# Setting up the row-position table and other constants for the expert blocks on the vector engine

A Trainium2 kernel in raw Bass, reviewed for correctness before it was run.

## The reference

~~~python
import numpy as np
import jax
import jax.numpy as jnp
def _softmax(x, axis=-1):
    return jax.nn.softmax(x, axis=axis)
def _gelu(x):
    return jax.nn.gelu(x, approximate=True)
def _silu(x):
    return jax.nn.silu(x)
def _sigmoid(x):
    return jax.nn.sigmoid(x)
def _layernorm(x, axis=-1, eps=1e-05):
    m = jnp.mean(x, axis=axis, keepdims=True)
    v = jnp.var(x, axis=axis, keepdims=True)
    return (x - m) / jnp.sqrt(v + eps)
def _scatter_add(tgt, idx, src, axis=0):
    return tgt.at[idx].add(src)
def _segment_sum(src, seg, n):
    return jax.ops.segment_sum(src, seg, n)
kernel_name = 'mk_sandwich_d2_jaxref_r8_1e046e'
def setup_inputs(seed: int=0):
    np.random.seed(seed)
    _w = jnp.asarray
    def _L0_attn_setup():
        import jax, jax.numpy as jnp
        import numpy as np
        D_MODEL = 256
        NHEAD = 32
        N_KV = 8
        HEAD_DIM = D_MODEL // NHEAD
        EPS = 1e-05
        def weight_quant(w):
            scale = jnp.maximum(jnp.mean(jnp.abs(w)), EPS)
            return jax.lax.stop_gradient(jnp.sign(w) * scale - w) + w
        def bitlinear(x, w):
            return x @ weight_quant(w).T
        key = jax.random.key(seed)
        k1, k2, k3, k4, k5 = jax.random.split(key, 5)
        B, S = (2, 256)
        return {'x': jax.random.normal(k1, (B, S, D_MODEL), dtype=jnp.float32), 'wq': jax.random.normal(k2, (D_MODEL, D_MODEL), dtype=jnp.float32) * 0.02, 'wk': jax.random.normal(k3, (N_KV * HEAD_DIM, D_MODEL), dtype=jnp.float32) * 0.02, 'wv': jax.random.normal(k4, (N_KV * HEAD_DIM, D_MODEL), dtype=jnp.float32) * 0.02, 'wo': jax.random.normal(k5, (D_MODEL, D_MODEL), dtype=jnp.float32) * 0.02}
    _L0_attn_in = _L0_attn_setup()
    def _L0_ffn_setup():
        import jax, jax.numpy as jnp
        import numpy as np
        B, S, D, H = (4, 256, 256, 1024)
        def fwht(x):
            orig_shape = x.shape
            n = orig_shape[-1]
            x = x.reshape(-1, n)
            h = 1
            while h < n:
                xb = x.reshape(-1, n // (2 * h), 2, h)
                a = xb[:, :, 0, :]
                b = xb[:, :, 1, :]
                x = jnp.stack([a + b, a - b], axis=2).reshape(-1, n)
                h *= 2
            scale = jnp.asarray(1.0 / np.sqrt(n), dtype=x.dtype)
            return (x * scale).reshape(orig_shape)
        key = jax.random.key(seed)
        kx, k1, k2, k3 = jax.random.split(key, 4)
        x = jax.random.normal(kx, (B, S, D), dtype=jnp.float32)
        W1 = jax.random.normal(k1, (H, D), dtype=jnp.float32) * (1.0 / np.sqrt(D))
        W2 = jax.random.normal(k2, (D, H), dtype=jnp.float32) * (1.0 / np.sqrt(H))
        W3 = jax.random.normal(k3, (H, D), dtype=jnp.float32) * (1.0 / np.sqrt(D))
        return {'x': x, 'W1': W1, 'W2': W2, 'W3': W3}
    _L0_ffn_in = _L0_ffn_setup()
    def _L1_attn_setup():
        import jax, jax.numpy as jnp
        import numpy as np
        B, T, D = (4, 512, 256)
        W_SCALE = 0.02
        key = jax.random.key(seed)
        ks = jax.random.split(key, 10)
        x = jax.random.normal(ks[0], (B, T, D), dtype=jnp.float32)
        Wk = jax.random.normal(ks[1], (D, D), dtype=jnp.float32) * W_SCALE
        Wv = jax.random.normal(ks[2], (D, D), dtype=jnp.float32) * W_SCALE
        Wr = jax.random.normal(ks[3], (D, D), dtype=jnp.float32) * W_SCALE
        Wo = jax.random.normal(ks[4], (D, D), dtype=jnp.float32) * W_SCALE
        bk = jnp.zeros((D,), jnp.float32)
        bv = jnp.zeros((D,), jnp.float32)
        br = jnp.zeros((D,), jnp.float32)
        bo = jnp.zeros((D,), jnp.float32)
        tmk = jax.random.uniform(ks[5], (D,), dtype=jnp.float32)
        tmv = jax.random.uniform(ks[6], (D,), dtype=jnp.float32)
        tmr = jax.random.uniform(ks[7], (D,), dtype=jnp.float32)
        u = jax.random.normal(ks[8], (D,), dtype=jnp.float32) * 0.1
        w = jax.random.uniform(ks[9], (D,), dtype=jnp.float32)
        return {'x': x, 'Wk': Wk, 'bk': bk, 'Wv': Wv, 'bv': bv, 'Wr': Wr, 'br': br, 'Wo': Wo, 'bo': bo, 'tmk': tmk, 'tmv': tmv, 'tmr': tmr, 'u': u, 'w': w}
    _L1_attn_in = _L1_attn_setup()
    def _L1_ffn_setup():
        import jax, jax.numpy as jnp
        import numpy as np
        H = 256
        F = 96
        E = 32
        K = 4
        SF = 704
        B, S = (1, 256)
        def _moe_forward(x, gate_w, wg, wu, wd, sg, su, sd, seg):
            T = x.shape[0]
            logits = x @ gate_w
            probs = jax.nn.softmax(logits, axis=-1)
            topw, topi = jax.lax.top_k(probs, K)
            topw = topw / jnp.sum(topw, axis=-1, keepdims=True)
            combine = jnp.zeros((T, E), x.dtype).at[jnp.arange(T)[:, None], topi].set(topw)
            def body(acc, ew):
                wg_e, wu_e, wd_e, c_e = ew
                h = jax.nn.silu(x @ wg_e) * (x @ wu_e)
                return (acc + c_e[:, None] * (h @ wd_e), None)
            out, _ = jax.lax.scan(body, jnp.zeros_like(x), (wg, wu, wd, combine.T))
            shared = jax.nn.silu(x @ sg) * (x @ su) @ sd
            out = out + jax.nn.sigmoid(x @ seg) * shared
            return out
        key = jax.random.key(seed)
        ks = jax.random.split(key, 9)
        rn = lambda k, sh, sc: jax.random.normal(k, sh, jnp.float32) * sc
        return {'hidden_states': rn(ks[0], (B, S, H), 1.0), 'gate_w': rn(ks[1], (H, E), 0.02), 'wg': rn(ks[2], (E, H, F), H ** (-0.5)), 'wu': rn(ks[3], (E, H, F), H ** (-0.5)), 'wd': rn(ks[4], (E, F, H), F ** (-0.5)), 'sg': rn(ks[5], (H, SF), H ** (-0.5)), 'su': rn(ks[6], (H, SF), H ** (-0.5)), 'sd': rn(ks[7], (SF, H), SF ** (-0.5)), 'seg': rn(ks[8], (H, 1), H ** (-0.5))}
    _L1_ffn_in = _L1_ffn_setup()
    _d = {'L0_attn_x': _L0_attn_in['x'], 'L0_attn_wq': _L0_attn_in['wq'], 'L0_attn_wk': _L0_attn_in['wk'], 'L0_attn_wv': _L0_attn_in['wv'], 'L0_attn_wo': _L0_attn_in['wo'], 'L0_ffn_W1': _L0_ffn_in['W1'], 'L0_ffn_W2': _L0_ffn_in['W2'], 'L0_ffn_W3': _L0_ffn_in['W3'], 'L1_attn_Wk': _L1_attn_in['Wk'], 'L1_attn_bk': _L1_attn_in['bk'], 'L1_attn_Wv': _L1_attn_in['Wv'], 'L1_attn_bv': _L1_attn_in['bv'], 'L1_attn_Wr': _L1_attn_in['Wr'], 'L1_attn_br': _L1_attn_in['br'], 'L1_attn_Wo': _L1_attn_in['Wo'], 'L1_attn_bo': _L1_attn_in['bo'], 'L1_attn_tmk': _L1_attn_in['tmk'], 'L1_attn_tmv': _L1_attn_in['tmv'], 'L1_attn_tmr': _L1_attn_in['tmr'], 'L1_attn_u': _L1_attn_in['u'], 'L1_attn_w': _L1_attn_in['w'], 'L1_ffn_gate_w': _L1_ffn_in['gate_w'], 'L1_ffn_wg': _L1_ffn_in['wg'], 'L1_ffn_wu': _L1_ffn_in['wu'], 'L1_ffn_wd': _L1_ffn_in['wd'], 'L1_ffn_sg': _L1_ffn_in['sg'], 'L1_ffn_su': _L1_ffn_in['su'], 'L1_ffn_sd': _L1_ffn_in['sd'], 'L1_ffn_seg': _L1_ffn_in['seg']}
    _x0 = _d['L0_attn_x']
    _d['L0_attn_x'] = jax.random.normal(jax.random.fold_in(jax.random.key(seed), 1), (2, 512, 256), dtype=_x0.dtype)
    del _x0
    return _d
def reference(L0_attn_x, L0_attn_wq, L0_attn_wk, L0_attn_wv, L0_attn_wo, L0_ffn_W1, L0_ffn_W2, L0_ffn_W3, L1_attn_Wk, L1_attn_bk, L1_attn_Wv, L1_attn_bv, L1_attn_Wr, L1_attn_br, L1_attn_Wo, L1_attn_bo, L1_attn_tmk, L1_attn_tmv, L1_attn_tmr, L1_attn_u, L1_attn_w, L1_ffn_gate_w, L1_ffn_wg, L1_ffn_wu, L1_ffn_wd, L1_ffn_sg, L1_ffn_su, L1_ffn_sd, L1_ffn_seg):
    def _L0_attn_ref(x, wq, wk, wv, wo):
        import jax, jax.numpy as jnp
        import numpy as np
        D_MODEL = 256
        NHEAD = 32
        N_KV = 8
        HEAD_DIM = D_MODEL // NHEAD
        EPS = 1e-05
        def weight_quant(w):
            scale = jnp.maximum(jnp.mean(jnp.abs(w)), EPS)
            return jax.lax.stop_gradient(jnp.sign(w) * scale - w) + w
        def bitlinear(x, w):
            return x @ weight_quant(w).T
        B, S, _ = x.shape
        G = NHEAD // N_KV
        q = bitlinear(x, wq).reshape(B, S, N_KV, G, HEAD_DIM)
        k = bitlinear(x, wk).reshape(B, S, N_KV, HEAD_DIM)
        v = bitlinear(x, wv).reshape(B, S, N_KV, HEAD_DIM)
        sm_scale = 1.0 / jnp.sqrt(jnp.asarray(HEAD_DIM, dtype=x.dtype))
        scores = jnp.einsum('bskgd,btkd->bkgst', q, k) * sm_scale
        causal = jnp.tril(jnp.ones((S, S), dtype=bool))
        scores = jnp.where(causal, scores, jnp.asarray(-jnp.inf, dtype=scores.dtype))
        probs = jax.nn.softmax(scores, axis=-1)
        out = jnp.einsum('bkgst,btkd->bskgd', probs, v)
        out = out.reshape(B, S, D_MODEL)
        return bitlinear(out, wo)
    def _L0_ffn_ref(x, W1, W2, W3):
        import jax, jax.numpy as jnp
        import numpy as np
        B, S, D, H = (4, 256, 256, 1024)
        def fwht(x):
            orig_shape = x.shape
            n = orig_shape[-1]
            x = x.reshape(-1, n)
            h = 1
            while h < n:
                xb = x.reshape(-1, n // (2 * h), 2, h)
                a = xb[:, :, 0, :]
                b = xb[:, :, 1, :]
                x = jnp.stack([a + b, a - b], axis=2).reshape(-1, n)
                h *= 2
            scale = jnp.asarray(1.0 / np.sqrt(n), dtype=x.dtype)
            return (x * scale).reshape(orig_shape)
        up_gate = jnp.einsum('bsd,hd->bsh', x, W1)
        up_lin = jnp.einsum('bsd,hd->bsh', x, W3)
        hidden = jax.nn.silu(up_gate) * up_lin
        hidden = fwht(hidden)
        out = jnp.einsum('bsh,dh->bsd', hidden, W2)
        return out
    def _L1_attn_ref(x, Wk, bk, Wv, bv, Wr, br, Wo, bo, tmk, tmv, tmr, u, w):
        import jax, jax.numpy as jnp
        import numpy as np
        B, T, D = (4, 512, 256)
        W_SCALE = 0.02
        xs = jnp.pad(x, ((0, 0), (1, 0), (0, 0)))[:, :-1]
        k = x * tmk + xs * (1.0 - tmk)
        v = x * tmv + xs * (1.0 - tmv)
        r = jax.nn.silu(x * tmr + xs * (1.0 - tmr))
        k = jnp.einsum('btd,ed->bte', k, Wk) + bk
        v = jnp.einsum('btd,ed->bte', v, Wv) + bv
        r = jnp.einsum('btd,ed->bte', r, Wr) + br
        def step(carry, kv_t):
            a, b = carry
            k_t, v_t = kv_t
            t = jnp.maximum(u + k_t, w)
            e1 = jnp.exp(-w - t)
            e2 = jnp.exp(u + k_t - t)
            a = e1 * a + e2 * v_t
            b = e1 * b + e2
            return ((a, b), a / b)
        a0 = jnp.zeros((x.shape[0], x.shape[2]), x.dtype)
        b0 = jnp.zeros_like(a0)
        _, wkv = jax.lax.scan(step, (a0, b0), (k.transpose(1, 0, 2), v.transpose(1, 0, 2)))
        wkv = wkv.transpose(1, 0, 2)
        return jnp.einsum('btd,ed->bte', wkv * r, Wo) + bo
    def _L1_ffn_ref(hidden_states, gate_w, wg, wu, wd, sg, su, sd, seg):
        import jax, jax.numpy as jnp
        import numpy as np
        H = 256
        F = 96
        E = 32
        K = 4
        SF = 704
        B, S = (1, 256)
        def _moe_forward(x, gate_w, wg, wu, wd, sg, su, sd, seg):
            T = x.shape[0]
            logits = x @ gate_w
            probs = jax.nn.softmax(logits, axis=-1)
            topw, topi = jax.lax.top_k(probs, K)
            topw = topw / jnp.sum(topw, axis=-1, keepdims=True)
            combine = jnp.zeros((T, E), x.dtype).at[jnp.arange(T)[:, None], topi].set(topw)
            def body(acc, ew):
                wg_e, wu_e, wd_e, c_e = ew
                h = jax.nn.silu(x @ wg_e) * (x @ wu_e)
                return (acc + c_e[:, None] * (h @ wd_e), None)
            out, _ = jax.lax.scan(body, jnp.zeros_like(x), (wg, wu, wd, combine.T))
            shared = jax.nn.silu(x @ sg) * (x @ su) @ sd
            out = out + jax.nn.sigmoid(x @ seg) * shared
            return out
        b, s, h = hidden_states.shape
        x = hidden_states.reshape(-1, h)
        out = _moe_forward(x, gate_w, wg, wu, wd, sg, su, sd, seg)
        return out.reshape(b, s, h)
    x = L0_attn_x
    x = x + _layernorm(_L0_attn_ref(_layernorm(x, axis=-1), L0_attn_wq, L0_attn_wk, L0_attn_wv, L0_attn_wo), axis=-1)
    x = x + _layernorm(_L0_ffn_ref(_layernorm(x, axis=-1), L0_ffn_W1, L0_ffn_W2, L0_ffn_W3), axis=-1)
    x = x + _layernorm(_L1_attn_ref(_layernorm(x, axis=-1), L1_attn_Wk, L1_attn_bk, L1_attn_Wv, L1_attn_bv, L1_attn_Wr, L1_attn_br, L1_attn_Wo, L1_attn_bo, L1_attn_tmk, L1_attn_tmv, L1_attn_tmr, L1_attn_u, L1_attn_w), axis=-1)
    x = x + _layernorm(_L1_ffn_ref(_layernorm(x, axis=-1), L1_ffn_gate_w, L1_ffn_wg, L1_ffn_wu, L1_ffn_wd, L1_ffn_sg, L1_ffn_su, L1_ffn_sd, L1_ffn_seg), axis=-1)
    return x
_drawn_inputs = setup_inputs
def setup_inputs(seed=0):
    import zlib
    import numpy as np
    out = dict(_drawn_inputs(seed))
    spreads = {'L1_attn_bk': (0.0, 0.693),
     'L1_attn_bv': (0.0, 0.1),
     'L1_attn_br': (0.0, 0.1),
     'L1_attn_bo': (0.0, 0.1)}
    factors = {'L1_attn_tmk': 4.343, 'L1_attn_u': 6.038}
    for name, (base, spread) in spreads.items():
        noise = np.random.default_rng([zlib.crc32(name.encode()), seed]).standard_normal(out[name].shape)
        drawn = base * np.exp(spread * noise) if base else spread * noise
        out[name] = jnp.asarray(drawn.astype(out[name].dtype))
    for name, factor in factors.items():
        out[name] = (out[name] * factor).astype(out[name].dtype)
    return out
~~~

## The kernel before

This version failed with a data race:

~~~text
RaceCondition: Single-core race (core 0)
WRITE(placf_151) without proper synchronization with prior op WRITE(placf_151) which is DVE instruction #406, but this WRITE is only synchronized with DVE instructions through #399.
Prior Instruction I-2197 : DVE TensorScalarPtr out=[dt.float32@placf_151_set+3072:[[48, 64], [1, 48]]] in=[dt.int32@placi_150_set+6192:[[96, 64], [1, 48]], -64] op0=AluOpType.add reverse0=False op1=AluOpType.bypass reverse1=False apply_transpose=False is_tensor_scalar_addr=False is_scalar_tensor_tensor=False is_tensor_tensor_scan=False negate_second_output=False  update:S[vector_order]++1
Current Instruction I-2198 : DVE TensorScalarPtr out=[dt.float32@placf_151_set+3074:[[48, 64], [3, 16]]] in=[dt.int32@placi_150_set+6144:[[96, 64], [1, 16]], 5056] op0=AluOpType.add reverse0=False op1=AluOpType.bypass reverse1=False apply_transpose=False is_tensor_scalar_addr=False is_scalar_tensor_tensor=False is_tensor_tensor_scan=False negate_second_output=False  update:S[vector_order]++1
~~~

Parts that the change does not touch are left out, as marked.

~~~python
from contextlib import ExitStack, contextmanager
import numpy as np
import concourse.bass as bass
from concourse import mybir
F32 = mybir.dt.float32
F32R = mybir.dt.float32r
BF16 = mybir.dt.bfloat16
U32 = mybir.dt.uint32
I32 = mybir.dt.int32
ALU = mybir.AluOpType
ACT = mybir.ActivationFunctionType
AX = mybir.AxisListType
P = 128
D = 256
DC = D // P
B, T = 2, 512
N = B * T
TILES = N // P
TPB = T // P
NKV, GQ, HD = 8, 4, 8
NG = B * NKV
HID = 1024
HC = HID // P
E, TOPK, F, SF = 32, 4, 96, 704
MC = -(-(E * F + SF) // P)
RW = 34
FIRST_SHARED = E * F // P
SHARED = MC - FIRST_SHARED
HB = P // 2
LIMITS = N // HB - 1
FREE = N * TOPK // HB
BLOCKS = (E + FREE) // 2
TRIOS = BLOCKS // 3
XW = D + 12
XR, YR = 4, 4
NOWHERE = float(1 << 20)
QRING, KP, MAX_AT = 4, 32, 33
TMR, TMK, TMV, UK, WD, BK, BV, BR = range(8)
MIXES = (TMK, TMV, TMR)
LN_EPS = 1e-5
QUANT_EPS = 1e-5
MASKED = -1e30
class Chain:
    def __init__(self, eng, sem):
        self.eng, self.sem, self.n, self.off = eng, sem, 0, 0
    def step(self, ins):
        ins.then_inc(self.sem, 1)
        self.n += 1
        return ins
    def settle(self):
        self.eng.wait_ge(self.sem, self.off + self.n)
# ... lines 52 to 62 left out
def sandwich_kernel(nc, x, consts, wq, wk, wv, wo, w1, w3, w2, mix_w, vecs, bo, route_w, moe_w,
                    select, out):
    ctx = ExitStack()
    with ctx:
        def sem(name):
            return ctx.enter_context(nc.semaphore(name))
        at = [(nc.sbuf_base + 31) // 32 * 32]
        SIZE = {F32: 4, F32R: 4, BF16: 2, U32: 4, I32: 4}
        def sb(name, shape, dt):
# ... lines 72 to 74 left out
            assert at[0] <= nc.sbuf_usable_end, (name, at[0])
            return t
        xa = sb("xa", [P, TILES, D], F32)
        xb = sb("xb", [P, TILES, D], F32)
# ... lines 79 to 113 left out
        def place(start, *wanted):
            at[0] = start
            made = [sb(*w) for w in wanted]
            return made, at[0]
        region = at[0]
        ahead = 4 * DC * HID * 4
# ... lines 120 to 167 left out
        (nb0, nb1, in0, in1, ex0, jump, lim0, own, onesE, pos, late, destf, dest), end = place(
# ... lines 169 to 172 left out
            ("destf", [P, TPB, TOPK], F32), ("dest", [P, TILES, TOPK], U32))
        (idn, placi, placf, thri, thr, blki, blk, blkA, blkB, etab, ids), end = place(
            end, ("idn", [P, TILES, TOPK], I32), ("placi", [P, 2 * BLOCKS], I32),
            ("placf", [P, BLOCKS], F32),
            ("thri", [P, LIMITS], I32), ("thr", [P, LIMITS], F32), ("blki", [P, 1], I32),
            ("blk", [P, 1], F32), ("blkA", [P, E], F32), ("blkB", [P, 4], F32),
# ... lines 179 to 205 left out
        def chunk(c, part):
            return schunk0[:, 0, part, :] if c == 0 else schunks[:, c - 1, part, :]
        ps = ctx.enter_context(nc.psum_tensor("ps", [P, 8, 512], F32))
        q_dram = nc.dram_tensor("q_parts_scratch", (2, D, N), F32).ap()
        k_dram = nc.dram_tensor("k_parts_scratch", (2, 2 * NKV * HD, N), F32).ap()
        m_dram = nc.dram_tensor("max_parts_scratch", (NG, 2, 4, T), F32).ap()
        x_sorted = nc.dram_tensor("x_sorted_scratch", (BLOCKS * P, XW), F32).ap()
        y_slots = nc.dram_tensor("y_slots_scratch", (N * TOPK, D), F32).ap()
# ... lines 214 to 346 left out
        ROWS = [(3, 0, 1), (3, 1, 1), (2, 0, 1), (2, 1, 1), (1, 0, 2), (0, 0, 2)]
        COLS = [[(0, 0, 0)], [(0, 1, 0)], [(1, 0, 0), (3, 0, 384)], [(1, 1, 0), (3, 1, 384)],
                [(2, 0, 0), (2, 1, 256)]]
        WHERE = {(t, 2 * hp + rg): (2 * p + rg, c)
                 for p, pieces in enumerate(COLS) for t, hp, c in pieces for rg in range(2)}
        RU, CU, QD = len(ROWS), len(COLS), 96
        SLOTS = NG + 4
        FIRST, PAIRS = 4, 4
        MT_AT, DIV_AT, OC_AT = 0, 0, 9
        ORDER = (("cols", 0), ("rows", 2), ("values", 0), ("cols", 1), ("rows", 3), ("cols", 2),
# ... lines 357 to 361 left out
        def lane(rg, rows):
            return slice(64 * rg, 64 * rg + rows)
        def col_unit(g, u):
            return 4 + (2 * CU * g + u) % 3
        def has(n, lag):
            return 0 <= n - lag < NG
        def col_bank(turn, b, k):
            return k if b == 0 and turn < 2 else 4 + 2 * b + k
        TURNS = {(0, 0): 0, (1, 0): 1, (0, 1): 2, (1, 1): 3, (3, 0): 4, (3, 1): 5}
        ALL_TURNS = {(0, 0): 0, (1, 0): 1, (0, 1): 2, (1, 1): 3, (2, 0): 4, (2, 1): 5,
                     (3, 0): 6, (3, 1): 7}
        NORMS = [(0, 0), (0, 1), (1, 0), (1, 1), (2, 0), (2, 1), (3, 0), (3, 1)]
        POWERS = [(0, 0, 0), (0, 0, 1), (0, 1, 0), (0, 1, 1), (1, 0, 0), (1, 0, 1), (2, 0, 0),
                  (1, 1, 0), (1, 1, 1), (2, 0, 1), (2, 1, 0), (2, 1, 1), (3, 0, 0), (3, 1, 0)]
        SCAN_STEPS = [(0, 0), (1, 0), (0, 1), (0, 2), (0, 3), (1, 1), (0, 4), (1, 2), (1, 3),
                      (1, 4)]
        def z_bank(part, b):
            return 2 if part == 0 and b == 0 else 4 if part == 3 else 4 + 2 * b
        def z_tile(part, b, t):
            return ps[:, z_bank(part, b) + t // 2, (t % 2) * D:(t % 2 + 1) * D]
        def half(n):
            return slice(HB * n, HB * (n + 1))
        def own_expert(i):
            return None if i % 3 == 2 else i // 3 * 2 + i % 3
        def first_rows(i):
            own = own_expert(i)
            return E * HB + i * HB, (E + BLOCKS + i // 3) * HB if own is None else own * HB
        block = ctx.enter_context(nc.Block())
        @block.sync
        def _(sp):
# ... lines 392 to 521 left out
            for i in range(BLOCKS):
# ... lines 523 to 525 left out
                for n, first in enumerate(first_rows(i)):
                    sp.dma_start(xblk[half(n), i % XR, :], x_sorted[first:first + HB, :])\
                        .then_inc(xb_in[i % XR], 16)
            for r in range(YR):
# ... lines 530 to 541 left out
        def _(pool):
# ... lines 543 to 555 left out
            pool.dma_start(hide_cols[:], consts[:, P:2 * P]).then_inc(s_constb, 16)
            for half in range(2):
                here, there = slice(64 * half, 64 * half + 64), slice(64 - 64 * half, P - 64 * half)
                pool.dma_start(swapped[here, :], consts[there, 0:P]).then_inc(s_constb, 16)
                pool.dma_start(hide_swap[here, :], consts[there, P:2 * P]).then_inc(s_constb, 16)
# ... lines 561 to 656 left out
            pool.iota(idn[:, :, :], [[P * TOPK, TILES], [1, TOPK]], base=0,
                      channel_multiplier=TOPK).then_inc(s_const2, 1)
            pool.iota(placi[:, 0:BLOCKS], [[HB, BLOCKS]], base=0, channel_multiplier=1)\
                .then_inc(s_const2, 1)
            pool.iota(placi[:, BLOCKS:2 * BLOCKS].rearrange("p (g m) -> p g m", m=3),
                      [[2 * HB, TRIOS], [HB, 3]], base=0, channel_multiplier=1)\
                .then_inc(s_const2, 1)
            pool.iota(thri[:, :], [[HB, LIMITS]], base=HB, channel_multiplier=0)\
                .then_inc(s_const2, 1)
            pool.iota(blki[:, :], [[0, 1]], base=0, channel_multiplier=1).then_inc(s_const2, 1)
# ... lines 667 to 677 left out
            def scatter(u):
                pool.wait_ge(dest_ready, u // TPB + 1)
                pool.wait_ge(dest_cols, u // TPB + 1)
                for j in range(TOPK):
                    pool.indirect_dma_start(
                        out=x_sorted, out_offset=bass.IndirectOffsetOnAxis(
                            ap=dest[:, u, j:j + 1], axis=0),
                        in_=rows[:, u, :], in_offset=None).then_inc(x_scattered, 16)
            power(6)
            power(7)
# ... lines 688 to 702 left out
            for i in range(BLOCKS):
                pool.wait_ge(ids_ready, i + 1)
                pool.wait_ge(by_ready, i + 1)
                pool.indirect_dma_start(
                    out=y_slots, out_offset=bass.IndirectOffsetOnAxis(
                        ap=ids[:, i:i + 1], axis=0),
                    in_=yblk[:, i % YR, :], in_offset=None, bounds_check=N * TOPK - 1,
                    oob_is_err=False).then_inc(y_out[i % YR], 16)
            power(14)
            power(15)
        @block.vector
        def _(dve):
# ... lines 715 to 734 left out
            for b in range(B):
# ... lines 736 to 742 left out
                chain.settle()
                dve.tensor_scalar(ve[:, h], mv[:, h, 1], LN_EPS, None, ALU.add).then_inc(ln_var, 1)
                if b == 0:
                    rows_of_batch(0)
# ... lines 747 to 757 left out
            chain.settle()
            dve.scalar_tensor_tensor(qsc[:, :], wsc[:, 0:1], float(np.float32(HD) ** -0.5),
                                     wsc[:, 1:2], ALU.mult, ALU.mult).then_inc(s_scale, 1)
            rows_of_batch(1)
# ... lines 762 to 779 left out
            chain.step(dve.tensor_tensor(ubk[:, :], vec[:, UK, :], vec[:, BK, :], ALU.add))
            chain.step(dve.tensor_scalar(nwd[:, :], vec[:, WD, :], -1.0, None, ALU.mult))
            chain.settle()
            dve.wait_ge(s_w2, 32)
# ... lines 784 to 792 left out
            def out_stats(part, b):
# ... lines 794 to 814 left out
                else:
                    dve.tensor_scalar(ve[:, h], mv[:, h, 1], LN_EPS, None, ALU.add)\
                        .then_inc(ln_var, 1)
            def out_apply(part, b):
# ... lines 819 to 821 left out
                if part == 0:
                    chain.step(dve.tensor_scalar(rstd[:, h], rstd[:, h], wsc[:, 3:4], None,
                                                 ALU.mult))
                    chain.settle()
# ... lines 826 to 836 left out
            def in_stats(part, b):
# ... lines 838 to 840 left out
                statistics(b, lambda t: new[:, b * TPB + t, :])
                dve.tensor_scalar(ve[:, h], mv[:, h, 1], LN_EPS, None, ALU.add)\
                    .then_inc(ln_var, 1)
            def in_apply(part, b):
# ... lines 845 to 912 left out
            slots(slot)
            split_low(1, 0)
            split_low(0, 1)
            def mlp_unit(u):
                par, bank = u % 2, 2 * (u % 2)
                dve.wait_ge(silu_done, u + 1)
                dve.wait_ge(up_u, u + 1)
                if u >= 2:
                    dve.wait_ge(h_hi_done, u - 1)
                dve.tensor_tensor(hf[:, par, :], sg[:, par, :], ps[:, bank + 1, :], ALU.mult)\
                    .then_inc(mul_done, 1)
                dve.wait_ge(h_hi_done, u + 1)
                if u >= 2:
                    dve.wait_ge(down_done, u - 1)
                dve.tensor_tensor(h_lo[:, par, :], hf[:, par, :], h_hi[:, par, :].bitcast(F32),
                                  ALU.subtract).then_inc(h_lo_done, 1)
            def mixes(b, q):
                for k in range(DC):
                    n = (3 * b + q) * DC + k
                    dve.wait_ge(mix_tmp, n + 1)
                    if n >= 2 * DC:
                        dve.wait_ge(mix_lo, n - 2 * DC + 1)
                    dve.scalar_tensor_tensor(
                        mixed[:, (3 * b + q) % 2, k, :], xT[:, k, 1:T + 1],
                        vec[:, MIXES[q], k:k + 1], mix[:, k, :], ALU.mult, ALU.add)\
                        .then_inc(mix_done, 1)
            def read_keys(b):
                dve.wait_ge(mix_done, 3 * (b + 1) * DC)
                for m in range(DC):
                    dve.wait_ge(proj_k, 2 * b + m + 1)
                    dve.tensor_scalar(decay[:, m, :], ps[:, 4 + 2 * b + m, :], ubk[:, m:m + 1],
                                      vec[:, WD, m:m + 1], ALU.add, ALU.max).then_inc(k_read, 1)
                    dve.tensor_scalar(gain[:, m, :], ps[:, 4 + 2 * b + m, :], ubw[:, m:m + 1],
                                      0.0, ALU.add, ALU.min).then_inc(k_read, 1)
            def scan(b, m, step):
                if step == 0:
                    dve.wait_ge(gain_done, 2 * b + m + 1)
                    dve.wait_ge(mix_lo, 3 * (b + 1) * DC)
                    dve.wait_ge(proj_v, 2 * b + m + 1)
                    dve.scalar_tensor_tensor(num[:, m, :], ps[:, 4 + 2 * b + m, :],
                                             vec[:, BV, m:m + 1], gain[:, m, :], ALU.add,
                                             ALU.mult).then_inc(v_read, 1)
                    chain.step(dve.tensor_tensor_scan(den[:, m, :], decay[:, m, :],
                                                      gain[:, m, :], 0.0, ALU.mult, ALU.add))
                    dve.wait_ge(v_read, 2 * b + m + 1)
                    chain.step(dve.tensor_tensor_scan(num[:, m, :], decay[:, m, :],
                                                      num[:, m, :], 0.0, ALU.mult, ALU.add))
                    chain.settle()
                elif step <= 2:
                    part = slice((step - 1) * T // 2, step * T // 2)
                    chain.step(dve.reciprocal(gain[:, m, part], den[:, m, part]))
                elif step == 3:
                    chain.settle()
                    chain.step(dve.tensor_tensor(num[:, m, :], num[:, m, :], gain[:, m, :],
                                                 ALU.mult))
                    chain.settle()
                    dve.wait_ge(proj_r, 2 * b + m + 1)
                    dve.scalar_tensor_tensor(den[:, m, :], ps[:, 4 + 2 * b + m, :],
                                             vec[:, BR, m:m + 1], num[:, m, :], ALU.add,
                                             ALU.mult).then_inc(wkv_done, 1)
                else:
                    dve.wait_ge(wkv_hi, 2 * b + m + 1)
                    dve.tensor_tensor(cols_lo[:, m, b * T:(b + 1) * T], den[:, m, :],
                                      cols_hi[:, m, b * T:(b + 1) * T].bitcast(F32),
                                      ALU.subtract).then_inc(wkv_lo, 1)
            def start_columns(b):
                if b >= 1:
                    dve.wait_ge(wkv_lo, DC * b)
                dve.memset(xT[:, :, 0:1], 0.0).then_inc(xt_zero, 1)
            dve.wait_ge(pv_done, NG)
            start_columns(0)
            for u in range(B * HC - 2):
                mlp_unit(u)
                if u == 1:
                    out_stats(0, 1)
                if u == 2:
                    out_apply(0, 1)
                if u == 3:
                    in_apply(0, 1)
                if u == 5:
                    split_low(1, 1)
                if u == HC - 1:
                    out_stats(1, 0)
                if u == HC:
                    out_apply(1, 0)
                    in_apply(1, 0)
                if 9 <= u < 12:
                    mixes(0, u - 9)
                if u == 12:
                    read_keys(0)
                if u == 13:
                    scan(0, 0, 0)
                    scan(0, 1, 0)
            for m, step in SCAN_STEPS[2:]:
                scan(0, m, step)
            start_columns(1)
            for u in range(B * HC - 2, B * HC):
                mlp_unit(u)
            out_stats(2, 0)
            out_stats(1, 1)
            out_apply(1, 1)
            out_apply(2, 0)
            in_stats(1, 1)
            in_stats(2, 0)
            in_apply(1, 1)
            in_apply(2, 0)
            def route_top(b):
                h = slice(b * TPB, (b + 1) * TPB)
                dve.wait_ge(route_mm, b + 1)
                chain.step(dve.tensor_copy(
                    logits[:, h, :],
                    ps[:, 5 + 2 * b, 0:TPB * RW].rearrange("p (t c) -> p t c", c=RW)))
                chain.settle()
                for t in range(b * TPB, (b + 1) * TPB):
                    chain.step(dve.max(top8[:, t, :], logits[:, t, 0:E]))
                chain.settle()
                for t in range(b * TPB, (b + 1) * TPB):
                    chain.step(dve.max_index(topi[:, t, :], top8[:, t, :], logits[:, t, 0:E]))
                chain.step(dve.tensor_tensor(
                    wtop[:, h, 0:TOPK], top8[:, h, 0:TOPK],
                    top8[:, h, 0:1].to_broadcast((P, TPB, TOPK)), ALU.subtract))
                dve.tensor_scalar(wtop[:, h, TOPK], logits[:, h, E], -1.0, None,
                                  ALU.mult).then_inc(route_ex, 1)
                chain.settle()
                chain.step(dve.tensor_copy(topf[:, h, :], topi[:, h, :]))
                shape = (P, TPB, TOPK, E)
                chain.settle()
                chain.step(dve.tensor_tensor(
                    eq[:, :, :, :], iota[:, :].unsqueeze(1).unsqueeze(1).to_broadcast(shape),
                    topf[:, h, 0:TOPK].unsqueeze(3).to_broadcast(shape), ALU.is_equal))
                chain.settle()
                dve.tensor_reduce(
                    mask[:, h, :], eq[:, :, :, :].rearrange("p t k e -> p t e k"), AX.X,
                    ALU.max).then_inc(mask_ready, 1)
            def route_weights(b):
                h = slice(b * TPB, (b + 1) * TPB)
                dve.wait_ge(route_exp, b + 1)
                chain.step(dve.tensor_reduce(wsum[:, h, 0], wtop[:, h, 0:TOPK], AX.X, ALU.add))
                chain.step(dve.tensor_scalar(wsum[:, h, 1], wtop[:, h, TOPK], 1.0, None, ALU.add))
                chain.settle()
                chain.step(dve.reciprocal(wsum[:, h, :], wsum[:, h, :]))
                chain.settle()
                dve.tensor_tensor(
                    wtop[:, h, 0:TOPK], wtop[:, h, 0:TOPK],
                    wsum[:, h, 0:1].to_broadcast((P, TPB, TOPK)), ALU.mult).then_inc(w_ready, 1)
            def free_places(row):
                return row.rearrange("p (g m) -> p g m", m=3)[:, :, 2]
            def block_constants():
                dve.wait_ge(s_const2, 7)
                chain.step(dve.memset(rows[:, :, D + TOPK:XW], 0.0))
                chain.step(dve.tensor_scalar(placf[half(0), :], placi[half(0), 0:BLOCKS],
                                             float(E * HB), None, ALU.add))
                chain.step(dve.tensor_scalar(placf[half(1), :], placi[half(1), BLOCKS:],
                                             float(-HB), None, ALU.add))
                chain.step(dve.tensor_scalar(
                    free_places(placf[half(1), :]), placi[half(1), 0:TRIOS],
                    float((E + BLOCKS - 1) * HB), None, ALU.add))
                chain.settle()
                chain.step(dve.tensor_copy(rows[:, :, D + TOPK + 1:D + 2 * TOPK + 1], idn[:, :, :]))
                chain.step(dve.tensor_copy(thr[:, :], thri[:, :]))
                chain.step(dve.tensor_copy(blk[:, :], blki[:, :]))
                chain.step(dve.tensor_scalar(before[:, :], hide_cols[:, :], 0.0, None,
                                             ALU.is_lt))
                chain.settle()
                dve.memset(blkB[:, :], 0.0).then_inc(s_ids, 1)
            def to_own(rank):
                chain.step(dve.scalar_tensor_tensor(
                    pos[:, :, :], rank, float(HB),
                    own[:, :].unsqueeze(1).to_broadcast((P, TPB, E)), ALU.is_lt, ALU.mult))
            def route_places(b):
                h = slice(b * TPB, (b + 1) * TPB)
                grid = (P, TPB, E)
                dve.wait_ge(rank_done, b + 1)
                rank = ps[:, 5 + 2 * b, 144:144 + TPB * E].rearrange("p (t e) -> p t e", e=E)
                total = ps[:, 5 + 2 * b, 272:272 + E]
                chain.step(dve.tensor_tensor(
                    over[:, :, :], total.unsqueeze(2).to_broadcast((P, E, LIMITS)),
                    thr[:, :].unsqueeze(1).to_broadcast((P, E, LIMITS)), ALU.is_gt))
                if b == 1:
                    chain.step(dve.tensor_tensor(
                        late[:, :, :], rank, lim0[:, :].unsqueeze(1).to_broadcast(grid),
                        ALU.is_ge))
                    to_own(rank)
                chain.settle()
                nb = (nb0, nb1)[b]
                chain.step(dve.tensor_reduce(nb[:, :], over[:, :, :], AX.X, ALU.add))
                chain.settle()
                if b == 0:
                    chain.step(dve.tensor_tensor_scan(in0[:, :], onesE[:, :], nb0[:, :], 0.0,
                                                      ALU.mult, ALU.add))
                    chain.step(dve.tensor_scalar(lim0[:, :], nb0[:, :], float(HB), float(HB),
                                                 ALU.mult, ALU.add))
                    chain.settle()
                    chain.step(dve.scalar_tensor_tensor(
                        ex0[:, :], in0[:, :], float(E - 1), nb0[:, :], ALU.add, ALU.subtract))
                    chain.settle()
                    chain.step(dve.tensor_tensor(own[:, :], iota[:, :], ex0[:, :], ALU.subtract))
                    chain.settle()
                    to_own(rank)
                    chain.settle()
                    chain.step(dve.tensor_tensor(
                        late[:, :, :], pos[:, :, :], ex0[:, :].unsqueeze(1).to_broadcast(grid),
                        ALU.add))
                else:
                    chain.step(dve.tensor_tensor(nb1[:, :], nb1[:, :], nb0[:, :], ALU.subtract))
                    chain.settle()
                    chain.step(dve.tensor_tensor_scan(in1[:, :], onesE[:, :], nb1[:, :],
                                                      in0[:, E - 1:E], ALU.mult, ALU.add))
                    chain.settle()
                    chain.step(dve.tensor_tensor(jump[:, :], in1[:, :], nb1[:, :], ALU.subtract))
                    chain.settle()
                    chain.step(dve.tensor_tensor(jump[:, :], jump[:, :], in0[:, :],
                                                 ALU.subtract))
                    chain.settle()
                    chain.step(dve.tensor_tensor(
                        late[:, :, :], late[:, :, :],
                        jump[:, :].unsqueeze(1).to_broadcast(grid), ALU.mult))
                    chain.settle()
                    chain.step(dve.tensor_tensor(
                        late[:, :, :], late[:, :, :],
                        ex0[:, :].unsqueeze(1).to_broadcast(grid), ALU.add))
                    chain.settle()
                    chain.step(dve.tensor_tensor(late[:, :, :], late[:, :, :], pos[:, :, :],
                                                 ALU.add))
                chain.settle()
                chain.step(dve.scalar_tensor_tensor(
                    pos[:, :, :], late[:, :, :], float(HB), rank, ALU.mult, ALU.add))
                chain.settle()
                shape = (P, TPB, TOPK, E)
                chain.step(dve.tensor_tensor(
                    eq[:, :, :, :], eq[:, :, :, :],
                    pos[:, :, :].unsqueeze(2).to_broadcast(shape), ALU.mult))
                chain.settle()
                chain.step(dve.tensor_reduce(destf[:, :, :], eq[:, :, :, :], AX.X, ALU.add))
                chain.settle()
                dve.tensor_copy(rows[:, h, D:D + TOPK], destf[:, :, :]).then_inc(dest_cols, 1)
                dve.tensor_copy(dest[:, h, :], destf[:, :, :]).then_inc(dest_ready, 1)
            def block_experts():
                chain.step(dve.tensor_scalar(blkA[:, :], in0[:, :], blk[:, 0:1], None, ALU.is_le))
                chain.settle()
                chain.step(dve.tensor_reduce(blkB[:, 0:1], blkA[:, :], AX.X, ALU.add))
                chain.settle()
                chain.step(dve.tensor_scalar(blkA[:, :], in1[:, :], blk[:, 0:1], None, ALU.is_le))
                chain.step(dve.tensor_scalar(blkB[:, 1:2], blkB[:, 0:1], float(E), -float(E),
                                             ALU.is_ge, ALU.mult))
                chain.settle()
                chain.step(dve.tensor_reduce(blkB[:, 2:3], blkA[:, :], AX.X, ALU.add))
                chain.step(dve.tensor_tensor(blkB[:, 0:1], blkB[:, 0:1], blkB[:, 1:2], ALU.add))
                chain.settle()
                chain.step(dve.tensor_tensor(blkB[:, 0:1], blkB[:, 0:1], blkB[:, 2:3], ALU.add))
                chain.settle()
                dve.tensor_scalar(blkB[:, 3:4], blkB[:, 0:1], float(E - 1), None, ALU.min)\
                    .then_inc(blk_ready, 1)
                dve.wait_ge(blk_row, 1)
                dve.tensor_copy(etab[:, :], ps[0:1, 7, 0:FREE]).then_inc(etab_ready, 1)
            def shared_unit(s):
                mlp_unit(B * HC + s)
            def mix_low(b, q):
                for k in range(DC):
                    dve.wait_ge(mix_hi, (3 * b + q) * DC + k + 1)
                    dve.tensor_tensor(m_lo[:, q, k, :], mixed[:, (3 * b + q) % 2, k, :],
                                      m_hi[:, q, k, :].bitcast(F32), ALU.subtract)\
                        .then_inc(mix_lo, 1)
            block_constants()
            mixes(1, 0)
            mix_low(1, 0)
            split_low(3, 0)
            mixes(1, 1)
            mix_low(1, 1)
            mixes(1, 2)
            mix_low(1, 2)
            read_keys(1)
            route_top(0)
            scan(1, 0, 0)
            scan(1, 1, 0)
            route_places(0)
            for step in range(1, 4):
                scan(1, 0, step)
            shared_unit(0)
            for step in range(1, 4):
                scan(1, 1, step)
            scan(1, 0, 4)
            scan(1, 1, 4)
            shared_unit(1)
            route_weights(0)
            shared_unit(2)
            out_stats(2, 1)
            shared_unit(3)
            out_apply(2, 1)
            shared_unit(4)
            in_apply(2, 1)
            shared_unit(5)
            split_low(3, 1)
            route_top(1)
            shared_unit(6)
            route_places(1)
            block_experts()
            route_weights(1)
            for s in range(7, 2 * SHARED):
                shared_unit(s)
            def block_in(i):
                dve.wait_ge(bt_done, i + 1)
# ... lines 1215 to 1217 left out
                at = xblk[:, i % XR, D:D + TOPK]
                chain.step(dve.scalar_tensor_tensor(at, at, placf[:, i:i + 1],
                                                    xblk[:, i % XR, D + TOPK + 1:D + 2 * TOPK + 1],
                                                    ALU.is_equal, ALU.mult))
# ... lines 1222 to 1274 left out
        def _(act):
# ... lines 1276 to 1509 left out
            for i in range(BLOCKS + 3):
                if i % 8 == 1 and 8 <= i <= 33:
                    diagonal(*divmod(i // 8 - 1, 2))
                c = i // 3
                if i % 3 == 0 and c < TRIOS - 1:
                    copy_weights(c, act.value_load(etab[0:1, BLOCKS + c:BLOCKS + c + 1],
                                                   min_val=0, max_val=E - 1))
# ... lines 1517 to 1523 left out
        def _(pe):
# ... lines 1525 to 1631 left out
            def rows_tile(b):
                return lambda t, k: rows[:, b * TPB + t, k * P:(k + 1) * P]
            att_v = att[:, :].rearrange("p (b k s c) -> p b k s c", b=B, k=DC, c=P)
            def att_tile(b):
                return lambda t, k: att_v[:, b, k, t, :]
            def out_product(b):
                pe.wait_ge(cols_l, DC * TURNS[0, b] + DC)
# ... lines 1639 to 1646 left out
            def three_passes(out, lhs_hi, lhs_lo, rhs_hi, rhs_lo, first, last):
                pe.matmul(out, lhs_hi, rhs_hi, start=first, stop=False)
                pe.matmul(out, lhs_lo, rhs_hi, start=False, stop=False)
                return pe.matmul(out, lhs_hi, rhs_lo, start=False, stop=last)
            def down(part, b, u, par, w_hi, w_lo, start):
                pe.wait_ge(h_lo_done, u + 1)
                for t in range(TPB):
                    ts = slice(t * P, (t + 1) * P)
                    pairs = ((h_hi, w_hi), (h_lo, w_hi), (h_hi, w_lo))
                    for n, (h, w) in enumerate(pairs):
                        mm = pe.matmul(z_tile(part, b, t), h[:, par, ts], w,
                                       start=start and n == 0 and t % 2 == 0, stop=False,
                                       skip_group_check=True)
                return mm
            def slot(n, par, pair):
                if n == 2:
# ... lines 1663 to 1672 left out
                for what, u in ORDER:
# ... lines 1674 to 1683 left out
                    if n == 1 and (what, u) == ("rows", 4):
                        pe.wait_ge(butterfly, 3)
                        pe.wait_ge(w2_split, 1)
                        for c in range(4):
                            for j, half in enumerate((w2hi, w2lo)):
                                mm = pe.matmul(
                                    ps[:, 4 + c, :], hadr[:, :],
                                    half[:, 2 * c:2 * c + 2, :].rearrange("p c d -> p (c d)"),
                                    start=(j == 0), stop=(j == 1))
                            mm.then_inc(w2_mm, 1)
# ... lines 1694 to 1766 left out
            def ranks(b):
                pe.wait_ge(s_ids, 1)
                pe.wait_ge(mask_ready, b + 1)
                row = ps[:, 5 + 2 * b, 144:144 + TPB * E]
                own = mask[:, b * TPB:(b + 1) * TPB, :].rearrange("p t e -> p (t e)")
                pe.matmul(row, before[:, :], own, start=True, stop=False, skip_group_check=True)
                for t in range(b * TPB):
                    pe.matmul(row.rearrange("p (t e) -> p t e", e=E), onesb[:, :],
                              mask[:, t, :].unsqueeze(1).to_broadcast((P, TPB, E)),
                              start=False, stop=False, skip_group_check=True)
                for t in range(1, TPB):
                    pe.matmul(row[:, t * E:], onesb[:, :], own[:, 0:(TPB - t) * E],
                              start=False, stop=t == TPB - 1, skip_group_check=True)
                for t in range((b + 1) * TPB):
# ... lines 1781 to 1819 left out
            def block_up(i, e):
                own, c = own_expert(i), i // 3
                pe.wait_ge(bt_copied, i + 1)
                if own is None and c < TRIOS - 1:
                    pe.wait_ge(w_copied, c + 1)
                for k in range(DC):
# ... lines 1826 to 1830 left out
                    else:
                        second = (wcopy[:, c % 2, k, :, :] if own is None
                                  else wgu[:, k, :, own * F:(own + 1) * F])
                        pe.matmul(up[half(0)], cols[:, half(0)], free, start=k == 0,
                                  stop=k == DC - 1)
                        mm = pe.matmul(up[half(1)], cols[:, half(1)], second, start=k == 0,
                                       stop=k == DC - 1)
                mm.then_inc(bu_done, 1)
# ... lines 1839 to 1842 left out
            def block_down(i, e):
# ... lines 1844 to 1851 left out
                else:
                    pe.matmul(ps[half(0), 4 + i % 2, 0:D], hcol[0:F, i % 2, half(0)], free,
                              start=True, stop=True)
                    mm = pe.matmul(ps[half(1), 4 + i % 2, 0:D], hcol[0:F, i % 2, half(1)],
                                   wdcopy[0:F, c % 2, :] if own is None else wd[0:F, own, :],
                                   start=True, stop=True)
                mm.then_inc(bd_done, 1)
# ... lines 1859 to 1945 left out
def kernel(**inputs):
# ... lines 1947 to 1951 left out
    def turned(w):
        return _np.ascontiguousarray(w.T)
    def by_part(w, heads):
        return _np.ascontiguousarray(
            w.reshape(D, heads, HD).transpose(0, 2, 1).reshape(D, heads * HD))
    def chunked(experts, shared):
        flat = _np.concatenate([
            experts.transpose(1, 0, 2).reshape(D, E * F), shared,
            _np.zeros((D, MC * P - E * F - SF), shared.dtype)], axis=1)
        return flat.reshape(DC, P, MC, P).transpose(2, 1, 0, 3).reshape(MC, P, D)
    place = _np.arange(P)
    had = _np.ones((1, 1), _np.float32)
    while had.shape[0] < P:
        had = _np.block([[had, had], [had, -had]])
    hide = _np.where(place[None, :] > place[:, None], _np.float32(MASKED), _np.float32(0))
    consts = _np.concatenate([
        _np.eye(P), hide, had, _np.tile(_np.arange(E), (P, 1))], axis=1)
# ... lines 1969 to 1996 left out
    for name, v in arrays.items():
        v = _np.ascontiguousarray(v)
        named[f"in_{name}"] = v
        aps.append(nc.dram_tensor(f"in_{name}", v.shape, _mybir.dt.from_np(v.dtype),
                                  kind="ExternalInput").ap())
    aps.append(nc.dram_tensor("out_x", (N, D), _mybir.dt.float32, kind="ExternalOutput").ap())
    sandwich_kernel(nc, *aps)
    r = _run(nc, [named], core_ids=[0])
    return r.results[0]["out_x"].reshape(B, T, D)
~~~

## The change

The table `placf` holds, for each block of 128 rows and each partition, the row of `x_sorted` that the partition was loaded from. Its upper half mixes two kinds of column: two of every three blocks carry an expert's own half-block, and the third carries one more free half-block. The change views the upper half as sixteen groups of three and fills the own columns with one instruction and the free columns with another. Each element is thus written once, and the two writes need no wait between them.

~~~diff
--- before.py
+++ after.py
@@ -1054,20 +1054,20 @@
                 chain.settle()
                 dve.tensor_tensor(
                     wtop[:, h, 0:TOPK], wtop[:, h, 0:TOPK],
                     wsum[:, h, 0:1].to_broadcast((P, TPB, TOPK)), ALU.mult).then_inc(w_ready, 1)
-            def free_places(row):
-                return row.rearrange("p (g m) -> p g m", m=3)[:, :, 2]
             def block_constants():
                 dve.wait_ge(s_const2, 7)
                 chain.step(dve.memset(rows[:, :, D + TOPK:XW], 0.0))
                 chain.step(dve.tensor_scalar(placf[half(0), :], placi[half(0), 0:BLOCKS],
                                              float(E * HB), None, ALU.add))
-                chain.step(dve.tensor_scalar(placf[half(1), :], placi[half(1), BLOCKS:],
-                                             float(-HB), None, ALU.add))
+                second = placf[half(1), :].rearrange("p (g m) -> p g m", m=3)
                 chain.step(dve.tensor_scalar(
-                    free_places(placf[half(1), :]), placi[half(1), 0:TRIOS],
-                    float((E + BLOCKS - 1) * HB), None, ALU.add))
+                    second[:, :, 0:2],
+                    placi[half(1), BLOCKS:].rearrange("p (g m) -> p g m", m=3)[:, :, 0:2],
+                    float(-HB), None, ALU.add))
+                chain.step(dve.tensor_scalar(second[:, :, 2], placi[half(1), 0:TRIOS],
+                                             float((E + BLOCKS - 1) * HB), None, ALU.add))
                 chain.settle()
                 chain.step(dve.tensor_copy(rows[:, :, D + TOPK + 1:D + 2 * TOPK + 1], idn[:, :, :]))
                 chain.step(dve.tensor_copy(thr[:, :], thri[:, :]))
                 chain.step(dve.tensor_copy(blk[:, :], blki[:, :]))
~~~

## The check

The check is the build for the chip, then a run in the instruction-level simulator with its race detector on. The run must end, and the outputs must be finite and agree with the reference within bounds. The ways it can end:

A. it passes
B. a data race: two accesses to the same memory (SBUF, PSUM or DRAM) that nothing orders, a PSUM bank conflict among them
C. a semaphore race: a wait that different increments can meet, or an increment or clear that is not ordered with a wait and can change what the wait sees
D. deadlock or hang: instructions wait on each other for ever, whether the build finds the cycle, the simulator stops, or the run times out
E. NaN or inf turns up in an output or on the way
F. wrong values: finite, but they differ from the reference by more than the check allows
G. a read of memory that was never written or still holds another tile's data, or an access out of bounds
H. the build refuses the kernel: no space, an operand or instruction that the hardware rules do not allow, or a check of the builder such as low-precision accumulation
I. the chip stops the program with an error

## The review, before the run

**The reported conflict.** The old code wrote all 48 columns of `placf[half(1), :]` and then rewrote every third column with no `chain.settle()` between. The VectorE page of the Trainium skill warns that the pipeline drain between two Vector instructions is not a data-visibility fence, so the report was genuine.

With FREE = 1024·4/64 = 64, BLOCKS = 48 and TRIOS = 16. `second[:, :, 0:2]` covers columns 3g and 3g+1, and `second[:, :, 2]` covers 3g+2. They are disjoint and together cover all 48 columns. The `half(0)` write is on other partitions.

**Strided overlap.** The two writes interleave, so a detector comparing only bounding ranges would still object. The message prints full access patterns. In the old run, `memset(rows[:, :, D + TOPK:XW])` also issued with nothing after DVE #399 waited for. It raised no report, although `in_apply(2, 0)` probably wrote the interleaved `rows[:, t, 0:D]` just before. Part of that body is not shown, so this is strong but not complete evidence of exact comparison.

**Shapes.** `second[:, :, 0:2]` is [64, 16, 2]. The input `placi[half(1), BLOCKS:]`, split the same way and cut to 0:2, is also [64, 16, 2]. The free write is [64, 16] from `placi[half(1), 0:TRIOS]`. Both sides start at partition 64. The int32-to-float32 add is the form already used, and all values stay below 6144, hence exact.

**Values.**
- Lower half: 64i + p + 2048 equals `E * HB + i * HB` + p.
- Upper own columns: the iota gives 128g + 64m + p. Minus 64 this is (2g+m)·64 + (p−64), which matches `own_expert(i)` = 2g+m.
- Upper free columns: 64g + p + 79·64 equals (E+BLOCKS+g)·64 + (p−64), which matches `first_rows`.

**Ordering around the table.** `dve.wait_ge(s_const2, 7)` precedes the reads of `placi`, and the old run got past it. The number of chained steps is unchanged at four before the first `chain.settle()`, so the order semaphore count is unchanged. That settle also separates the `rows` memset from the `idn` copy into the same columns. `block_in` reads `placf` much later, after many settles.

**Code after the old stopping point.** The old run stopped here, so everything later in DVE order is unproven for this version.
- `route_top`: top8, topi, topf and eq each have a settle between writer and reader. `wtop[:, h, 0:TOPK]` and `wtop[:, h, TOPK]` are disjoint.
- `route_places`: ex0 = 31 + exclusive sum, so rank + 64·ex0 is the correct free row. Ranks below 64 are moved to row 64e + rank. For batch 1, `jump` = in1 − nb1 − in0 is the right shift for ranks at or above lim0. `pos`, `late`, `over` and `eq` are reused only after settles.
- `block_experts`: when the batch-0 count is below 32, every in1 exceeds the block index, so the second count is 0. Otherwise −32 is added. The result is clamped to 31, as `value_load` needs.
- Extra half-blocks are at most floor((4096−k)/64) ≤ 63 for k nonempty experts. Free half 63 is therefore never used, which agrees with `c < TRIOS - 1`.
- `block_up` puts two accumulation groups on partitions 0–63 and 64–127. The skill's PSUM page clears written bits per bank and quadrant, so neither start disturbs the other.
- DVE's `blkB` memset increments only `s_ids`, but later chain waits cover it before `block_experts` writes there.

**Least trusted.** The block pipeline in the omitted lines deserves the least trust: reuse of `wcopy[:, c % 2]` between ACT and PE, the initial contents of unused `x_sorted` rows, and the `ids` built from the `placf` match. A second race or a wrong pad id there would now surface for the first time. No shown line has such a fault.

Chances: A 0.64, B 0.14, C 0.02, D 0.04, E 0.03, F 0.07, G 0.03, H 0.02, I 0.01.

Forecast: A

## The result

The version passed the check. It also gave the right result on a Trainium2 chip.

## Why

The earlier run decides the main point. It stopped on one pair of writes to `placf`: all 48 columns of partitions 64–127 at `placf_151_set+3072:[[48, 64], [1, 48]]`, then every third column at `+3074:[[48, 64], [3, 16]]`. Both were VectorE instructions, and the second was ordered only behind DVE instruction #399, not behind #406. The 16 shared columns were written twice with no wait between. The diff changes only these lines, and the new version passes.

**Why the two writes no longer conflict.** BLOCKS is 48 and TRIOS is 16. `second[:, :, 0:2]` names columns 3g and 3g+1, and `second[:, :, 2]` names column 3g+2, for g from 0 to 15. That is 32 plus 16 columns, with none shared and none missing. The lower-half write uses partitions 0–63. The writes interleave in address range, so the pass also shows that the detector accepted these interleaved writes, which share no element. Widening both `0:2` slices to `0:3` would restore the double write. Keeping the old pair with a `chain.settle()` between would also order them, but that was not run.

**Why the values are right.** The table must hold the row of `x_sorted` from which each partition was loaded, because `block_in` keeps an id only where the stored destination `ALU.is_equal` the `placf` entry.
- The iotas run over all partitions, so the upper half starts at p = 64, and both constants subtract one HB for it.
- Own columns give 128g + 64m + p − 64, which is `own * HB` plus p − 64, with own = 2g + m.
- Free columns give 64g + p + 79·64, which is `(E + BLOCKS + i // 3) * HB` plus p − 64.
- With `E + BLOCKS` in place of `E + BLOCKS - 1`, every free entry would be 64 too high. The match would miss the rows in the upper free half-blocks.

All values are below 6144, so float32 holds them exactly.

**What orders the rest of the setup.** `dve.wait_ge(s_const2, 7)` stands before the reads of `placi`. Four chained steps precede the first `chain.settle()`, as before, so its wait target is unchanged. That settle also separates the `memset` of `rows[:, :, D + TOPK:XW]` from the `idn` copy into part of the same columns; without it there would be another double write of the old kind.

The `blkB` memset counts on `s_ids`, not on the chain. `pe.wait_ge(s_ids, 1)` in `ranks` stands before the rank matmuls, and `dve.wait_ge(rank_done, b + 1)` in `route_places` stands before `block_experts` writes `blkB`. The lines that raise `rank_done` are left out. Later chain waits give a second order, since the race message counts a wait as covering all DVE instructions through a given one.

**What was first exercised here.** The old run stopped before the instructions that follow in VectorE order. The pass covers them too:
- In `route_places`, `pos`, `late` and `eq` are rewritten only after settles.
- Scatter waits on both `dest_ready` and `dest_cols`, since two separate copies produce the destinations and the columns carried in `rows`.
- The extra half-blocks number at most 63, so index 63 is never needed. This agrees with the missing copy at `c = TRIOS - 1`.

**What is not settled.** The runs do not show whether the old double write would have given wrong values, because the detector stopped first. The reuse of `wcopy` and the contents of unused `x_sorted` rows are vouched for by the pass and the chip run alone. Routing patterns other than the checked inputs were not run.

## On a chip

A simulator pass leaves open how closely two Vector instructions without a wait overlap in the real pipeline; the VectorE page of the Trainium skill measures stale reads between such neighbours. By the code, the two new writes share no element and neither reads the other's output, so their order does not matter. The reported chip run gave the right result, but other routing inputs were not run.

## The review in hindsight

The forecast was right. The step that decided it was the column count: "`second[:, :, 0:2]` covers columns 3g and 3g+1, and `second[:, :, 2]` covers 3g+2. They are disjoint and together cover all 48 columns." Working both constants back to `own_expert` and `first_rows` then closed the chance of wrong values in the table.

The doubt about interleaved ranges was argued from an `in_apply` write that the review itself called only probable. The pass now answers it directly.

One argument was thinner than it needed to be. For `blkB` the review said "later chain waits cover it" and quoted no line. Another path is in the printed code, apart from the increment of `rank_done`, which is left out: `pe.wait_ge(s_ids, 1)` in `ranks`, then `dve.wait_ge(rank_done, b + 1)` in `route_places`.

It was also right to treat everything after the old stopping point as unproven and to check what is printed of it. The 0.14 kept for a second race fitted that.

## What to carry to other kernels

When one VectorE instruction fills a region and the next corrects part of it, the two writes need a wait or an explicit drain between them, even though both are on one engine. Where the final pattern is regular, splitting it into writes that share no element removes the double write. Whatever reads the result or writes the inputs still needs a wait or an explicit drain that covers it, and in PSUM a write of 1- or 2-byte elements can replace a whole 4-byte word. After such a split, count the elements to see that none is shared or missing, and recompute each value from the index that the consumer uses. A race report also stops the run early, so read the code after the stopping point as untested.
